# Finer projection pieces and an earlier first projection in attention, with a re-pipelined token loop in the expert layer

A Trainium2 kernel in raw Bass, reviewed for correctness before it was run.

## The reference

~~~python
import numpy as np
import jax
import jax.numpy as jnp
def _softmax(x, axis=-1):
    return jax.nn.softmax(x, axis=axis)
def _gelu(x):
    return jax.nn.gelu(x, approximate=True)
def _silu(x):
    return jax.nn.silu(x)
def _sigmoid(x):
    return jax.nn.sigmoid(x)
def _layernorm(x, axis=-1, eps=1e-05):
    m = jnp.mean(x, axis=axis, keepdims=True)
    v = jnp.var(x, axis=axis, keepdims=True)
    return (x - m) / jnp.sqrt(v + eps)
def _scatter_add(tgt, idx, src, axis=0):
    return tgt.at[idx].add(src)
def _segment_sum(src, seg, n):
    return jax.ops.segment_sum(src, seg, n)
kernel_name = 'mk_seq_preln_d2_jaxref_r4_1a75cc'
def setup_inputs(seed: int=0):
    np.random.seed(seed)
    _w = jnp.asarray
    def _L0_attn_setup():
        import jax, jax.numpy as jnp
        import numpy as np
        DIM = 1024
        N_HEADS = 32
        N_KV_HEADS = 8
        HEAD_DIM = DIM // N_HEADS
        N_REP = N_HEADS // N_KV_HEADS
        THETA = 10000.0
        B, S = (4, 256)
        def _rope_cos_sin(seq_len):
            freqs = 1.0 / THETA ** (jnp.arange(0, HEAD_DIM, 2, dtype=jnp.float32) / HEAD_DIM)
            t = jnp.arange(seq_len, dtype=jnp.float32)
            ang = jnp.outer(t, freqs)
            return (jnp.cos(ang), jnp.sin(ang))
        def _apply_rope(x, cos, sin):
            xr = x[..., 0::2]
            xi = x[..., 1::2]
            c = cos[None, :, None, :]
            s = sin[None, :, None, :]
            out_r = xr * c - xi * s
            out_i = xr * s + xi * c
            return jnp.stack([out_r, out_i], axis=-1).reshape(x.shape)
        key = jax.random.key(seed)
        ks = jax.random.split(key, 5)
        sc = 1.0 / np.sqrt(DIM).astype(np.float32)
        x = jax.random.normal(ks[0], (B, S, DIM), jnp.float32)
        wq = jax.random.normal(ks[1], (DIM, N_HEADS * HEAD_DIM), jnp.float32) * sc
        wk = jax.random.normal(ks[2], (DIM, N_KV_HEADS * HEAD_DIM), jnp.float32) * sc
        wv = jax.random.normal(ks[3], (DIM, N_KV_HEADS * HEAD_DIM), jnp.float32) * sc
        wo = jax.random.normal(ks[4], (N_HEADS * HEAD_DIM, DIM), jnp.float32) * sc
        return {'x': x, 'wq': wq, 'wk': wk, 'wv': wv, 'wo': wo}
    _L0_attn_in = _L0_attn_setup()
    def _L0_ffn_setup():
        import jax, jax.numpy as jnp
        import numpy as np
        N_STREAMS = 4
        DIM = 256
        SINKHORN_ITERS = 50
        SINKHORN_TAU = 0.1
        RMS_EPS = 1.1920929e-07
        def sinkhorn_log(logits, num_iters=SINKHORN_ITERS, tau=SINKHORN_TAU):
            Z = logits / tau
            u0 = jnp.zeros(Z.shape[:-1], Z.dtype)
            v0 = jnp.zeros_like(u0)
            def step(carry, _):
                u, v = carry
                u = -jax.nn.logsumexp(Z + v[..., None, :], axis=-1)
                v = -jax.nn.logsumexp(Z + u[..., :, None], axis=-2)
                return ((u, v), None)
            (u, v), _ = jax.lax.scan(step, (u0, v0), None, length=num_iters)
            return jnp.exp(Z + u[..., :, None] + v[..., None, :])
        key = jax.random.key(seed)
        ks = jax.random.split(key, 6)
        B, T = (4, 512)
        n, C = (N_STREAMS, DIM)
        wd = n * C
        x = jax.random.normal(ks[0], (B, T, wd), dtype=jnp.float32)
        W_res = 0.01 * jax.random.normal(ks[1], (n * n, wd), dtype=jnp.float32)
        W_pre = 0.01 * jax.random.normal(ks[2], (n, wd), dtype=jnp.float32)
        W_post = 0.01 * jax.random.normal(ks[3], (n, wd), dtype=jnp.float32)
        H_res_base = jnp.full((n, n), -0.5, dtype=jnp.float32)
        H_res_base = H_res_base.at[jnp.arange(n), jnp.arange(n)].set(0.0)
        H_pre_base = jnp.zeros((n,), dtype=jnp.float32).at[0].set(1.0)
        H_post_base = jnp.zeros((n,), dtype=jnp.float32)
        gate = jnp.array([5.0], dtype=jnp.float32)
        W_branch = 1.0 / np.sqrt(C) * jax.random.normal(ks[4], (C, C), dtype=jnp.float32)
        return {'x': x, 'W_res': W_res, 'W_pre': W_pre, 'W_post': W_post, 'H_res_base': H_res_base, 'H_pre_base': H_pre_base, 'H_post_base': H_post_base, 'gate': gate, 'W_branch': W_branch}
    _L0_ffn_in = _L0_ffn_setup()
    def _L1_attn_setup():
        import jax, jax.numpy as jnp
        import numpy as np
        HIDDEN = 1024
        NHQ = 32
        NHKV = 8
        HEAD_DIM = HIDDEN // NHQ
        THETA = 10000.0
        def _rope(x, theta_base):
            b, h, s, d = x.shape
            inv_freq = 1.0 / theta_base ** (jnp.arange(0, d, 2, dtype=jnp.float32)[:d // 2] / d)
            freqs = jnp.arange(s, dtype=jnp.float32)[:, None] * inv_freq[None, :]
            cos = jnp.cos(freqs).astype(x.dtype)
            sin = jnp.sin(freqs).astype(x.dtype)
            x1, x2 = (x[..., :d // 2], x[..., d // 2:])
            return jnp.concatenate([x1 * cos - x2 * sin, x2 * cos + x1 * sin], axis=-1)
        key = jax.random.key(seed)
        ks = jax.random.split(key, 5)
        std = 1.0 / np.sqrt(HIDDEN)
        x = jax.random.normal(ks[0], (2, 512, HIDDEN), dtype=jnp.float32)
        Wq = jax.random.normal(ks[1], (HIDDEN, HIDDEN), dtype=jnp.float32) * std
        Wk = jax.random.normal(ks[2], (HIDDEN, NHKV * HEAD_DIM), dtype=jnp.float32) * std
        Wv = jax.random.normal(ks[3], (HIDDEN, NHKV * HEAD_DIM), dtype=jnp.float32) * std
        Wo = jax.random.normal(ks[4], (HIDDEN, HIDDEN), dtype=jnp.float32) * std
        return {'x': x, 'Wq': Wq, 'Wk': Wk, 'Wv': Wv, 'Wo': Wo}
    _L1_attn_in = _L1_attn_setup()
    def _L1_ffn_setup():
        import jax, jax.numpy as jnp
        import numpy as np
        B, S, D, O, E, R = (4, 512, 1024, 1024, 8, 16)
        SCALING = 32.0 / 16.0
        MAX_THRESHOLD = 0.125
        key = jax.random.key(seed)
        ks = jax.random.split(key, 8)
        return {'x': jax.random.normal(ks[0], (B, S, D), jnp.float32), 'W_base': jax.random.normal(ks[1], (O, D), jnp.float32) * (1.0 / np.sqrt(D)), 'b_base': jax.random.normal(ks[2], (O,), jnp.float32) * 0.02, 'W_gate': jax.random.normal(ks[3], (E, D), jnp.float32) * (1.0 / np.sqrt(D)), 'W_thr': jax.random.normal(ks[4], (D,), jnp.float32) * (1.0 / np.sqrt(D)), 'b_thr': jax.random.normal(ks[5], (1,), jnp.float32) * 0.02, 'A_w': jax.random.normal(ks[6], (E, R, D), jnp.float32) * (1.0 / np.sqrt(D)), 'B_w': jax.random.normal(ks[7], (E, O, R), jnp.float32) * (1.0 / np.sqrt(R))}
    _L1_ffn_in = _L1_ffn_setup()
    _d = {'L0_attn_x': _L0_attn_in['x'], 'L0_attn_wq': _L0_attn_in['wq'], 'L0_attn_wk': _L0_attn_in['wk'], 'L0_attn_wv': _L0_attn_in['wv'], 'L0_attn_wo': _L0_attn_in['wo'], 'L0_ffn_W_res': _L0_ffn_in['W_res'], 'L0_ffn_W_pre': _L0_ffn_in['W_pre'], 'L0_ffn_W_post': _L0_ffn_in['W_post'], 'L0_ffn_H_res_base': _L0_ffn_in['H_res_base'], 'L0_ffn_H_pre_base': _L0_ffn_in['H_pre_base'], 'L0_ffn_H_post_base': _L0_ffn_in['H_post_base'], 'L0_ffn_gate': _L0_ffn_in['gate'], 'L0_ffn_W_branch': _L0_ffn_in['W_branch'], 'L1_attn_Wq': _L1_attn_in['Wq'], 'L1_attn_Wk': _L1_attn_in['Wk'], 'L1_attn_Wv': _L1_attn_in['Wv'], 'L1_attn_Wo': _L1_attn_in['Wo'], 'L1_ffn_W_base': _L1_ffn_in['W_base'], 'L1_ffn_b_base': _L1_ffn_in['b_base'], 'L1_ffn_W_gate': _L1_ffn_in['W_gate'], 'L1_ffn_W_thr': _L1_ffn_in['W_thr'], 'L1_ffn_b_thr': _L1_ffn_in['b_thr'], 'L1_ffn_A_w': _L1_ffn_in['A_w'], 'L1_ffn_B_w': _L1_ffn_in['B_w']}
    _x0 = _d['L0_attn_x']
    _d['L0_attn_x'] = jax.random.normal(jax.random.fold_in(jax.random.key(seed), 1), (2, 1024, 1024), dtype=_x0.dtype)
    del _x0
    return _d
def reference(L0_attn_x, L0_attn_wq, L0_attn_wk, L0_attn_wv, L0_attn_wo, L0_ffn_W_res, L0_ffn_W_pre, L0_ffn_W_post, L0_ffn_H_res_base, L0_ffn_H_pre_base, L0_ffn_H_post_base, L0_ffn_gate, L0_ffn_W_branch, L1_attn_Wq, L1_attn_Wk, L1_attn_Wv, L1_attn_Wo, L1_ffn_W_base, L1_ffn_b_base, L1_ffn_W_gate, L1_ffn_W_thr, L1_ffn_b_thr, L1_ffn_A_w, L1_ffn_B_w):
    def _L0_attn_ref(x, wq, wk, wv, wo):
        import jax, jax.numpy as jnp
        import numpy as np
        DIM = 1024
        N_HEADS = 32
        N_KV_HEADS = 8
        HEAD_DIM = DIM // N_HEADS
        N_REP = N_HEADS // N_KV_HEADS
        THETA = 10000.0
        B, S = (4, 256)
        def _rope_cos_sin(seq_len):
            freqs = 1.0 / THETA ** (jnp.arange(0, HEAD_DIM, 2, dtype=jnp.float32) / HEAD_DIM)
            t = jnp.arange(seq_len, dtype=jnp.float32)
            ang = jnp.outer(t, freqs)
            return (jnp.cos(ang), jnp.sin(ang))
        def _apply_rope(x, cos, sin):
            xr = x[..., 0::2]
            xi = x[..., 1::2]
            c = cos[None, :, None, :]
            s = sin[None, :, None, :]
            out_r = xr * c - xi * s
            out_i = xr * s + xi * c
            return jnp.stack([out_r, out_i], axis=-1).reshape(x.shape)
        bsz, seq_len, _ = x.shape
        q = (x @ wq).reshape(bsz, seq_len, N_HEADS, HEAD_DIM)
        k = (x @ wk).reshape(bsz, seq_len, N_KV_HEADS, HEAD_DIM)
        v = (x @ wv).reshape(bsz, seq_len, N_KV_HEADS, HEAD_DIM)
        cos, sin = _rope_cos_sin(seq_len)
        q = _apply_rope(q, cos, sin)
        k = _apply_rope(k, cos, sin)
        k = jnp.repeat(k, N_REP, axis=2)
        v = jnp.repeat(v, N_REP, axis=2)
        scores = jnp.einsum('bqhd,bkhd->bhqk', q, k) / np.float32(np.sqrt(HEAD_DIM))
        mask = jnp.triu(jnp.full((seq_len, seq_len), -jnp.inf, dtype=scores.dtype), k=1)
        scores = scores + mask
        attn = jax.nn.softmax(scores.astype(jnp.float32), axis=-1).astype(q.dtype)
        out = jnp.einsum('bhqk,bkhd->bqhd', attn, v).reshape(bsz, seq_len, N_HEADS * HEAD_DIM)
        return out @ wo
    def _L0_ffn_ref(x, W_res, W_pre, W_post, H_res_base, H_pre_base, H_post_base, gate, W_branch):
        import jax, jax.numpy as jnp
        import numpy as np
        N_STREAMS = 4
        DIM = 256
        SINKHORN_ITERS = 50
        SINKHORN_TAU = 0.1
        RMS_EPS = 1.1920929e-07
        def sinkhorn_log(logits, num_iters=SINKHORN_ITERS, tau=SINKHORN_TAU):
            Z = logits / tau
            u0 = jnp.zeros(Z.shape[:-1], Z.dtype)
            v0 = jnp.zeros_like(u0)
            def step(carry, _):
                u, v = carry
                u = -jax.nn.logsumexp(Z + v[..., None, :], axis=-1)
                v = -jax.nn.logsumexp(Z + u[..., :, None], axis=-2)
                return ((u, v), None)
            (u, v), _ = jax.lax.scan(step, (u0, v0), None, length=num_iters)
            return jnp.exp(Z + u[..., :, None] + v[..., None, :])
        B, T, nC = x.shape
        n = N_STREAMS
        C = nC // n
        x_norm = x * jax.lax.rsqrt(jnp.mean(x * x, axis=-1, keepdims=True) + RMS_EPS)
        H_res_logits = (x_norm @ W_res.T).reshape(B, T, n, n) + H_res_base
        H_pre_logits = x_norm @ W_pre.T + H_pre_base
        H_post_logits = x_norm @ W_post.T + H_post_base
        H_res = sinkhorn_log(H_res_logits)
        H_pre = jax.nn.softmax(H_pre_logits, axis=-1)
        H_post = jax.nn.softmax(H_post_logits, axis=-1)
        g = jax.nn.sigmoid(gate)[0]
        I = jnp.eye(n, dtype=H_res.dtype)
        H_res = (1.0 - g) * I + g * H_res
        x_streams = x.reshape(B, T, n, C)
        x_pre = jnp.einsum('btnc,btn->btc', x_streams, H_pre)
        y = x_pre @ W_branch
        x_mixed = jnp.einsum('btij,btjc->btic', H_res, x_streams)
        y_distributed = jnp.einsum('btc,btn->btnc', y, H_post)
        return (x_mixed + y_distributed).reshape(B, T, nC)
    def _L1_attn_ref(x, Wq, Wk, Wv, Wo):
        import jax, jax.numpy as jnp
        import numpy as np
        HIDDEN = 1024
        NHQ = 32
        NHKV = 8
        HEAD_DIM = HIDDEN // NHQ
        THETA = 10000.0
        def _rope(x, theta_base):
            b, h, s, d = x.shape
            inv_freq = 1.0 / theta_base ** (jnp.arange(0, d, 2, dtype=jnp.float32)[:d // 2] / d)
            freqs = jnp.arange(s, dtype=jnp.float32)[:, None] * inv_freq[None, :]
            cos = jnp.cos(freqs).astype(x.dtype)
            sin = jnp.sin(freqs).astype(x.dtype)
            x1, x2 = (x[..., :d // 2], x[..., d // 2:])
            return jnp.concatenate([x1 * cos - x2 * sin, x2 * cos + x1 * sin], axis=-1)
        b, s, _ = x.shape
        q_per_kv = NHQ // NHKV
        q = (x @ Wq).reshape(b, s, NHQ, HEAD_DIM).transpose(0, 2, 1, 3)
        k = (x @ Wk).reshape(b, s, NHKV, HEAD_DIM).transpose(0, 2, 1, 3)
        v = (x @ Wv).reshape(b, s, NHKV, HEAD_DIM).transpose(0, 2, 1, 3)
        q = _rope(q, THETA)
        k = _rope(k, THETA)
        qg = q.reshape(b, NHKV, q_per_kv, s, HEAD_DIM)
        scores = jnp.einsum('bkgqd,bkmd->bkgqm', qg, k) / np.sqrt(HEAD_DIM)
        causal = jnp.tril(jnp.ones((s, s), dtype=bool))
        scores = jnp.where(causal, scores, -jnp.inf)
        attn = jax.nn.softmax(scores, axis=-1)
        out = jnp.einsum('bkgqm,bkmd->bkgqd', attn, v)
        out = out.reshape(b, NHQ, s, HEAD_DIM).transpose(0, 2, 1, 3).reshape(b, s, HIDDEN)
        return out @ Wo
    def _L1_ffn_ref(x, W_base, b_base, W_gate, W_thr, b_thr, A_w, B_w):
        import jax, jax.numpy as jnp
        import numpy as np
        B, S, D, O, E, R = (4, 512, 1024, 1024, 8, 16)
        SCALING = 32.0 / 16.0
        MAX_THRESHOLD = 0.125
        base = jnp.einsum('bsd,od->bso', x, W_base) + b_base
        xf = x.reshape(-1, D)
        gate = jax.nn.softmax(xf @ W_gate.T, axis=-1)
        thr = jax.nn.sigmoid(xf @ W_thr + b_thr[0]) * MAX_THRESHOLD
        adapted = gate - thr[:, None]
        selected = (adapted >= 0).astype(x.dtype)
        w = adapted * selected
        wsum = jnp.sum(w, axis=-1, keepdims=True)
        wsum = jnp.where(wsum == 0, jnp.ones_like(wsum), wsum)
        w = w / wsum
        h = jnp.einsum('nd,erd->ner', xf, A_w)
        moe = jnp.einsum('ner,ne,eor->no', h, w, B_w) * SCALING
        return base + moe.reshape(base.shape)
    x = L0_attn_x
    x = x + _L0_attn_ref(_layernorm(x, axis=-1), L0_attn_wq, L0_attn_wk, L0_attn_wv, L0_attn_wo)
    x = x + _L0_ffn_ref(_layernorm(x, axis=-1), L0_ffn_W_res, L0_ffn_W_pre, L0_ffn_W_post, L0_ffn_H_res_base, L0_ffn_H_pre_base, L0_ffn_H_post_base, L0_ffn_gate, L0_ffn_W_branch)
    x = x + _L1_attn_ref(_layernorm(x, axis=-1), L1_attn_Wq, L1_attn_Wk, L1_attn_Wv, L1_attn_Wo)
    x = x + _L1_ffn_ref(_layernorm(x, axis=-1), L1_ffn_W_base, L1_ffn_b_base, L1_ffn_W_gate, L1_ffn_W_thr, L1_ffn_b_thr, L1_ffn_A_w, L1_ffn_B_w)
    return x
_drawn_inputs = setup_inputs
def setup_inputs(seed=0):
    import zlib
    import numpy as np
    out = dict(_drawn_inputs(seed))
    spreads = {'L0_ffn_H_post_base': (0.0, 0.8)}
    factors = {'L0_ffn_W_pre': 2.796, 'L1_ffn_b_base': 7.017}
    for name, (base, spread) in spreads.items():
        noise = np.random.default_rng([zlib.crc32(name.encode()), seed]).standard_normal(out[name].shape)
        drawn = base * np.exp(spread * noise) if base else spread * noise
        out[name] = jnp.asarray(drawn.astype(out[name].dtype))
    for name, factor in factors.items():
        out[name] = (out[name] * factor).astype(out[name].dtype)
    return out
~~~

## The kernel before

This version passed the check below.

Parts that the change does not touch are left out, as marked.

~~~python
from contextlib import ExitStack, contextmanager
import numpy as np
import concourse.bass as bass
from concourse import mybir
F32 = mybir.dt.float32
F32R = mybir.dt.float32r
BF16 = mybir.dt.bfloat16
ALU = mybir.AluOpType
ACT = mybir.ActivationFunctionType
AX = mybir.AxisListType
P = 128
B, S, D = 2, 1024, 1024
T = B * S
NT = T // P
ST_ = S // P
KC = D // P
HD = 32
NG = 8
GH = 4
BANK = 512
NQC = S // BANK
NX_BUF = 6
LN_EPS = 1e-5
RMS_EPS = 1.1920929e-07
THETA = 10000.0
MASKED = -1e30
N_WCHUNK = 12
ds = bass.ds
UNITS = [(qc, ki) for qc in range(NQC) for ki in range(4 * qc + 4)]
NU = len(UNITS)
DIAGONAL = [e for e, (qc, ki) in enumerate(UNITS) if ki >= 4 * qc]
CHUNK_END = [e for e, (qc, ki) in enumerate(UNITS) if ki == 4 * qc + 3]
def unit_offset(e):
    qc, ki = UNITS[e]
    return max(0, ki * P - qc * BANK)
def score_uses():
    out = []
    for qt in range(ST_):
        for kc in range(qt // 4 + 1):
            n = min(BANK, (qt + 1) * P - kc * BANK)
            m = BANK // n if BANK % n == 0 else 1
            for h in range(0, GH, m):
                out.append((qt, kc, n, tuple(range(h, h + m)), kc == qt // 4))
    return out
USES = score_uses()
SECOND_HALF = [qt for qt, *_ in USES].index(ST_ // 2)
PIECES = 4
def columns(step):
    what, e, _ = step
    n = BANK - unit_offset(e)
    return 2 * max(n, BANK // 2) if what == "ST" else 4 * n
def iteration(full_s=True, proj=True):
    steps = [[("ST", e + 1, 0), ("ST", e + 1, 1), ("PV", e, 0), ("PV", e, 1)] for e in range(NU)]
    steps[-1] = steps[-1][2:]
    after = {step: [] for unit in steps for step in unit}
    first = []
    if proj:
        first = [("P", 0, 0)]
        for i, step in enumerate(steps[0][:3]):
            after[step] += [("P", 0, i + 1)]
        after[steps[0][0]] += [("WS", 0)]
        after[steps[1][1]] += [("HI", 0)]
        after[steps[2][0]] += [("LO", 0)]
        after[steps[2][0]] += [("WL", 0)]
        after[steps[5][0]] += [("RS", 0)]
        after[steps[10][1]] += [("P", 1, 0)]
        after[steps[10][2]] += [("P", 1, 1), ("RK", 0)]
        after[steps[10][3]] += [("P", 1, 2), ("P", 1, 3)]
    if full_s:
        window = [step for unit in steps[1:10] for step in unit]
        total, done, k = sum(map(columns, window)), 0, 0
        for step in window:
            done += columns(step)
            while k < len(USES) and k * total < done * len(USES) - total // 2:
                after[step] += [("S", k)]
                k += 1
        assert k == len(USES)
        after[steps[10][1]] += [("MT", 0)]
    after[steps[10][1]] += [("NORM", 0)]
    order = [("ST", 0, 0), ("ST", 0, 1)] + ([("HI", 1), ("LO", 1), ("RS", 1)] if full_s else []) + first
    for unit in steps:
        for step in unit:
            order += [step] + after[step]
    return order + [("NORM", 1)]
def prologue():
    order = []
    for p in range(6):
        for c in range(2):
            for i in range(PIECES):
                order += [("P", p, c, i)]
        if p in VALUES:
            order += [("VT", p, 0), ("VT", p, 1)]
    k = 0
    out = []
    for step in order:
        out.append(step)
        if step[0] == "P" and (step[1] == VALUES[1] or step[1:3] == (5, 0)):
            n = 4 if step[3] % 2 == 0 or step[1:4] in ((4, 0, 1), (4, 0, 3)) else 3
            for _ in range(min(n, len(USES) - k)):
                out.append(("S", k))
                k += 1
            if k == len(USES):
                out.append(("MT", 0))
                k += 1
    assert k == len(USES) + 1
    return out
VALUES = (3, 4)
LO_ORDER = (0, 1, 2, 5)
def bank_plan(order, spare=()):
    last, plan, n, held = {}, {}, 0, None
    for step in order:
        what = step[0]
        if what == "P" and step[-1] == 0:
            held = spare[len([k for k in plan if k[0] == "P"]) % len(spare)] if spare else \
                min((0, 1), key=lambda x: last.get(x, -1))
            plan[step[:-1]] = [None, held, last.get(held, -1)]
        if what == "P" and step[-1] == PIECES - 1:
            plan[step[:-1]][0] = n
            last[held], held = n, None
            n += 1
        if what in ("S", "MT", "VT"):
            bank = min((x for x in (0, 1) if x != held), key=lambda x: last.get(x, -1))
            plan[step] = [n, bank, last.get(bank, -1)]
            last[bank] = n
            n += 1
    return plan, n
def attention(nc, sem, layer, x_in, wqkv, cos_in, sin_in, swap, oT_d):
    kT_d = nc.dram_tensor(f"kT_{layer}", (2, B, NG * HD, S), F32, kind="Internal").ap()
    q_d = nc.dram_tensor(f"q_{layer}", (2, 2, P, S), F32, kind="Internal").ap()
    m_d = nc.dram_tensor(f"rowmax_{layer}", (2, GH * ST_, P), F32, kind="Internal").ap()
    scale = 1.0 / float(np.sqrt(np.float32(HD)))
    s = {n: sem(f"a{layer}_{n}") for n in (
        "const", "table", "xl0", "xl1", "xl2", "xl3", "xl4", "xl5", "stats", "pow", "z_ready", "zT_ready", "zT_hi", "zT_evac",
        "wl0", "wl1", "w_hi", "w_ready", "sh_ready", "sh_free", "roped", "q_hi", "q_lo", "v_ready",
        "k_out", "q_out", "qs00", "qs01", "qs10", "qs11", "ks0", "ks1", "mx_ready", "mT_ready", "m_out", "mr0", "mr1", "st_ready",
        "exp_done", "mask_done", "pv_done", "acc_copied", "norm_done", "vg_ready", "os0", "os1",
        "pool_turn", "sp_turn", "pe_turn")}
    x_loaded, w_loaded = [s[f"xl{i}"] for i in range(NX_BUF)], (s["wl0"], s["wl1"])
    max_row, o_stored = (s["mr0"], s["mr1"]), (s["os0"], s["os1"])
    stacked, k_stacked = [[s[f"qs{i}{c}"] for c in range(2)] for i in range(2)], (s["ks0"], s["ks1"])
    QS, KS = 3 * 16, 3 * 16
    ZT0, W0, SH0, R0, E0, PV0, AC0, N0, ST0, DMA0 = 4, 2, 1, 4, 2, 2, 2, 1, 2, 16
    pro, body, body6, body7 = prologue(), iteration(), iteration(proj=False), iteration(False, False)
    plan_pro, U_PRO = bank_plan(pro, spare=(2, 3, 4, 5))
    plan = {id(order): bank_plan(order)[0] for order in (body, body6, body7)}
    U_IT, U_IT6 = bank_plan(body)[1], bank_plan(body6)[1]
    U_BATCH = U_PRO + 6 * U_IT + U_IT6
    RB = 20
    with ExitStack() as ctx:
        def sb(name, shape, dt=F32):
            return ctx.enter_context(nc.sbuf_tensor(f"a{layer}_{name}", shape, dt))
        ident = sb("ident", [P, P])
        identb = sb("identb", [P, P], BF16)
        negmask = sb("negmask", [P, P], BF16)
# ... lines 155 to 169 left out
        vT = sb("vT", [P, S])
        vall = sb("vall", [P, ST_, NG * HD])
        vg = [sb(f"vg{i}", [P, ST_, HD]) for i in range(2)]
        prob = [sb(f"prob{i}", [P, GH, BANK]) for i in range(2)]
        mx = sb("mx", [P, 2, GH * ST_])
        mT = sb("mT", [GH * ST_, P])
        pvs = sb("pvs", [P, BANK])
        dens = sb("dens", [P, BANK])
        oT = [sb(f"oT{i}", [P, BANK]) for i in range(2)]
        pst = ctx.enter_context(nc.psum_tensor(f"a{layer}_pst", [P, 2, 2, BANK], F32))
        psh = ctx.enter_context(nc.psum_tensor(f"a{layer}_psh", [P, 2, BANK], F32))
        ppv = ctx.enter_context(nc.psum_tensor(f"a{layer}_ppv", [P, BANK], F32))
        pden = ctx.enter_context(nc.psum_tensor(f"a{layer}_pden", [P, BANK], F32))
        xbuf = [x[:, :] for x in xin] + [p[:, 2 * i:2 * i + 2, :].rearrange("p h n -> p (h n)")
                                         for p in prob for i in range(2)]
        X_LOADS = [len(range(i, ST_, NX_BUF)) for i in range(NX_BUF)]
        mx_hq = [mx[:, i, :].rearrange("p (h q) -> p h q", q=ST_) for i in range(2)]
        block = ctx.enter_context(nc.Block())
        def bank(i):
            return psh[:, i, :] if i < 2 else pst[:, (i - 2) // 2, i % 2, :]
        def over_groups(b, eng, group):
            u0 = b * U_BATCH + U_PRO
            with eng.Fori(0, NG // 2 - 1) as j:
                for par in range(2):
# ... lines 194 to 197 left out
        def _(sp):
# ... lines 199 to 256 left out
            with sp.Fori(0, B) as b:
                for t in range(ST_):
                    if t == 2:
                        sp.wait_ge(s["pv_done"], PV0 + b * NG * NU)
                    if t >= NX_BUF:
                        sp.wait_ge(s["zT_ready"], ZT0 + (b * ST_ + t - NX_BUF) * 2 + 2)
                    i = t % NX_BUF
                    sp.dma_start(xbuf[i], x_in[ds((b * ST_ + t) * P, P), :]).then_inc(x_loaded[i], 16)
                for p in range(2, 8):
                    load_w(b * N_WCHUNK + p, p, p % 2)
# ... lines 267 to 283 left out
            for par in range(2):
                sp.wait_ge(w_loaded[par], 16 * (B * N_WCHUNK // 2 + 1))
        @block.gpsimd
        def _(pool):
# ... lines 288 to 319 left out
            with pool.Fori(0, B) as b:
                for t in range(ST_):
                    pool.wait_ge(s["stats"], b * ST_ + t + 1)
                    pool.tensor_tensor(mv[t % 2][:, 3:4], mv[t % 2][:, 2:3], nhalf[:, :], ALU.pow)\
                        .then_inc(s["pow"], 1)
# ... lines 325 to 329 left out
        def _(act):
# ... lines 331 to 365 left out
            with act.Fori(0, B) as b:
                for t in range(ST_):
                    for half in range(2):
                        n = 2 * t + half
                        act.wait_ge(s["zT_ready"], ZT0 + b * 2 * ST_ + n + 1)
                        act.activation(xT[0][:, 4 * half:4 * half + 4, t * P:(t + 1) * P],
                                       pst[:, n // 2 % 2, n % 2, :].rearrange("p (k n) -> p k n", n=P),
# ... lines 373 to 386 left out
        def _(dve):
# ... lines 388 to 412 left out
            def max_rows(u, at):
                dve.tensor_tensor(mx_hq[0][:, :, 4:], mx_hq[0][:, :, 4:], mx_hq[1][:, :, 4:], ALU.max)\
                    .then_inc(s["mx_ready"], 1)
                dve.wait_ge(s["sh_ready"], u + 1)
                dve.tensor_copy(mT[:, :], psh[0:GH * ST_, at, 0:P]).then_inc(s["sh_free"], 1)
                dve.drain().then_inc(s["mT_ready"], 1)
            def group(order, b, g, gh, par, u):
                n = b * NG + g
                for step in order:
# ... lines 422 to 437 left out
                    if what == "NORM":
# ... lines 439 to 444 left out
                        dve.tensor_tensor(oT[k][:, :], pvs[:, :], dens[:, :], ALU.mult).then_inc(s["norm_done"], 1)
            dve.drain().then_inc(s["zT_evac"], ZT0)
            dve.drain().then_inc(s["w_ready"], W0)
            dve.drain().then_inc(s["sh_free"], SH0)
# ... lines 449 to 452 left out
            with dve.Fori(0, B) as b:
                for t in range(ST_ + 2):
# ... lines 455 to 463 left out
                    if 1 <= t <= ST_:
                        i, tile = (t - 1) % 2, xbuf[(t - 1) % NX_BUF]
                        dve.wait_ge(s["pow"], b * ST_ + t)
                        dve.tensor_scalar(tile, tile, mv[i][:, 0:1], mv[i][:, 3:4],
                                          ALU.subtract, ALU.mult).then_inc(s["z_ready"], 1)
                    if t >= 2:
                        for half in range(2):
                            n = 2 * (t - 2) + half
                            dve.wait_ge(s["zT_hi"], b * 2 * ST_ + n + 1)
                            at = (slice(None), slice(4 * half, 4 * half + 4), slice((t - 2) * P, (t - 1) * P))
                            dve.tensor_tensor(xT[1][at], pst[:, n // 2 % 2, n % 2, :].rearrange("p (k n) -> p k n", n=P),
                                              xT[0][at].bitcast(F32), ALU.subtract).then_inc(s["zT_evac"], 1)
                for step in pro:
                    what, p = step[:2]
# ... lines 478 to 494 left out
                    if what == "VT":
                        i, at, _ = plan_pro[step]
                        c = step[2]
                        dve.wait_ge(s["sh_ready"], b * U_BATCH + i + 1)
                        dve.tensor_copy(vall[:, 4 * c:4 * c + 4, (p - VALUES[0]) * P:(p - VALUES[0] + 1) * P],
                                        bank(at).rearrange("p (k n) -> p k n", n=P)).then_inc(s["sh_free"], 1)
# ... lines 501 to 504 left out
                    if what == "MT":
                        i, at, _ = plan_pro[step]
                        dve.drain()
                        dve.wait_ge(s["m_out"], DMA0 + b * NG * 16)
                        max_rows(b * U_BATCH + i, at)
                over_groups(b, dve, group)
        @block.tensor
        def _(pe):
            def project(n, u, where, par, c, piece):
                _, at, prev = where
                if piece == 0:
                    pe.wait_ge(s["w_ready"], W0 + n + 1)
                    pe.wait_ge(s["sh_free"], SH0 + u + prev + 1)
                passes = [(k, a, x) for k in range(KC) for a, x in ((0, 0), (0, 1), (1, 0))]
                step = len(passes) // PIECES
                for i in range(piece * step, (piece + 1) * step):
                    k, a, x = passes[i]
                    mm = pe.matmul(bank(at), w[par][a][:, k, :], xT[x][:, k, c * BANK:(c + 1) * BANK],
                                   start=(i == 0), stop=(i == len(passes) - 1))
                if piece == PIECES - 1:
                    mm.then_inc(s["sh_ready"], 1)
            def row_scores(u, where, par, k):
                _, at, prev = where
                qt, kc, n, heads, last = USES[k]
                pe.wait_ge(s["sh_free"], SH0 + u + prev + 1)
                for i, h in enumerate(heads):
                    mm = pe.matmul(psh[:, at, i * n:(i + 1) * n], qst[par][0:96, h, qt * P:(qt + 1) * P],
                                   kst[par][0:96, kc * BANK:kc * BANK + n], start=True, stop=not last,
                                   skip_group_check=True)
                    if last:
                        mm = pe.matmul(psh[:, at, (i + 1) * n - P:(i + 1) * n], identb[:, :], negmask[:, :],
                                       start=False, stop=True, skip_group_check=True)
                mm.then_inc(s["sh_ready"], 1)
            def transpose_max(n, u, where):
                _, at, prev = where
                pe.wait_ge(s["mx_ready"], n + 1)
                pe.wait_ge(s["sh_free"], SH0 + u + prev + 1)
                pe.transpose(psh[0:GH * ST_, at, 0:P], mx[:, 0, :], ident[:, :]).then_inc(s["sh_ready"], 1)
            def group(order, b, g, gh, par, u):
                n = b * NG + g
                for step in order:
                    what, k = step[:2]
                    if what == "P":
                        project(b * N_WCHUNK + g + 6, u, plan[id(order)][step[:-1]], par, k, step[-1])
                    if what == "S":
                        if k == 0:
                            pe.wait_ge(k_stacked[1 - par], (b * 4 + gh + par + 1) * KS)
                        if k in (0, SECOND_HALF):
                            pe.wait_ge(stacked[1 - par][int(k > 0)], (b * 4 + gh + par + 1) * QS)
                        row_scores(u, plan[id(order)][step], 1 - par, k)
                    if what == "MT":
                        transpose_max(n + 1, u, plan[id(order)][step])
                    if what == "ST":
                        qc, ki = UNITS[k]
                        half = step[2]
                        off = min(unit_offset(k), BANK // 2)
                        if k == 0 and half == 0:
                            pe.wait_ge(max_row[par], (b * 4 + gh + 1) * 16)
                        pe.wait_ge(s["exp_done"], (n * NU + k) * 2 + half + 1)
# ... lines 564 to 568 left out
                    if what == "PV":
# ... lines 570 to 572 left out
                        if part == 0:
                            if k == 0:
                                pe.wait_ge(s["vg_ready"], n + 1)
                            if k in DIAGONAL:
                                pe.wait_ge(s["mask_done"], n * len(DIAGONAL) + DIAGONAL.index(k) + 1)
                            else:
                                pe.wait_ge(s["exp_done"], E0 + (n * NU + k) * 2 + 2)
                            if ki == 0:
                                pe.wait_ge(s["acc_copied"], (n * 2 + qc) * 2 + 2)
                        acc, lhs = ((ppv, vg[par][:, ki, :]), (pden, ones[:, :]))[part]
                        for h in range(GH):
                            mm = pe.matmul(acc[h * HD:(h + 1) * HD, off:], lhs, prob[k % 2][:, h, off:],
                                           start=(ki == 0), stop=(ki == 4 * qc + 3), skip_group_check=True)
                        if part == 1:
                            mm.then_inc(s["pv_done"], 1)
            pe.wait_ge(s["const"], 1)
            pe.sem_inc(s["zT_ready"], ZT0)
            pe.sem_inc(s["pv_done"], PV0)
            pe.sem_inc(s["st_ready"], ST0)
            with pe.Fori(0, B) as b:
                pe.wait_ge(s["exp_done"], E0 + b * NG * NU * 2)
                for t in range(ST_):
                    pe.wait_ge(s["z_ready"], b * ST_ + t + 1)
                    for half in range(2):
                        n = 2 * t + half
                        pe.wait_ge(s["zT_evac"], b * 2 * ST_ + n + 1)
                        for k in range(4):
                            tr = pe.transpose(pst[:, n // 2 % 2, n % 2, k * P:(k + 1) * P],
                                              xbuf[t % NX_BUF][:, (4 * half + k) * P:(4 * half + k + 1) * P], ident[:, :])
                        tr.then_inc(s["zT_ready"], 1)
                pe.wait_ge(s["zT_evac"], ZT0 + (b + 1) * 2 * ST_)
                for step in pro:
                    what, p = step[:2]
                    u = b * U_BATCH
                    if what == "P":
                        project(b * N_WCHUNK + p, u, plan_pro[step[:-1]], p % 2, step[2], step[3])
                    if what == "VT":
                        _, at, prev = plan_pro[step]
                        c = step[2]
                        if c == 0:
                            pe.wait_ge(s["roped"], R0 + (b * N_WCHUNK + p) * 2 + 2)
                        pe.wait_ge(s["sh_free"], SH0 + u + prev + 1)
                        for k in range(4):
                            tr = pe.transpose(psh[:, at, k * P:(k + 1) * P],
                                              vT[:, (4 * c + k) * P:(4 * c + k + 1) * P], ident[:, :])
                        tr.then_inc(s["sh_ready"], 1)
                    if what == "S":
                        if p == 0:
                            pe.wait_ge(k_stacked[0], (b * 4 + 1) * KS)
                        if p in (0, SECOND_HALF):
                            pe.wait_ge(stacked[0][int(p > 0)], (b * 4 + 1) * QS)
                        row_scores(u, plan_pro[step], 0, p)
                    if what == "MT":
                        transpose_max(b * NG, u, plan_pro[step])
                pe.wait_ge(s["sh_free"], SH0 + b * U_BATCH + U_PRO)
                pe.sem_inc(s["pe_turn"], 1)
                over_groups(b, pe, group)
def output_projection(nc, sem, layer, oT_d, wo, x_in, x_out):
# ... lines 631 to 635 left out
    TURNS = NT // 4
    with ExitStack() as ctx:
        def sb(name, shape, dt=F32):
            return ctx.enter_context(nc.sbuf_tensor(f"o{layer}_{name}", shape, dt))
# ... lines 640 to 644 left out
        pout = ctx.enter_context(nc.psum_tensor(f"o{layer}_pout", [P, 2, 2, BANK], F32))
        block = ctx.enter_context(nc.Block())
        @block.sync
        def _(sp):
# ... lines 649 to 654 left out
            for i in range(2):
                sp.sem_inc(stored[i], DMA0)
            load_w(0)
            load_o(0, 0)
# ... lines 659 to 672 left out
            with sp.Fori(0, TURNS - 1) as j:
                turn(j, True)
            turn(TURNS - 1, False)
            for i in range(2):
                sp.wait_ge(stored[i], DMA0 + 16 * NT // 2)
# ... lines 678 to 739 left out
NS = 4
C = D // NS
NL = NS * NS + 2 * NS
SINKHORN_ITERS = 50
TAU = 0.1
def mixing_layer(nc, sem, oT_d, wo, x_in, w24, base24, gate, w_branch, x_out):
# ... lines 746 to 752 left out
    HALF = NS // 2
    with ExitStack() as ctx:
        def sb(name, shape, dt=F32):
            return ctx.enter_context(nc.sbuf_tensor(f"h_{name}", shape, dt))
# ... lines 757 to 784 left out
        pout = ctx.enter_context(nc.psum_tensor("h_pout", [P, 2, BANK], F32))
        pz = ctx.enter_context(nc.psum_tensor("h_pz", [P, 2, BANK], F32))
        plg = ctx.enter_context(nc.psum_tensor("h_plg", [P, 2, BANK], F32))
        ppre = ctx.enter_context(nc.psum_tensor("h_ppre", [P, BANK], F32))
        py = ctx.enter_context(nc.psum_tensor("h_py", [P, BANK], F32))
# ... lines 790 to 851 left out
        def _(act):
# ... lines 853 to 862 left out
            def copy_logits(t, par):
                act.wait_ge(s["logit"], LG0 + t + 1)
                act.activation(tile(lg, t), plg[:, par, 0:NL], ACT.Copy).then_inc(s["read"], 1)
            act.drain().then_inc(s["zT"], ZT0)
            act.drain().then_inc(s["read"], RD0)
            act.drain().then_inc(s["preT"], PT0)
            act.drain().then_inc(s["y"], Y0)
            for k in range(KC):
                act.wait_ge(w_loaded[k], 16)
                act.activation(w[:, 0, k, :], wraw[k], ACT.Copy).then_inc(s["w_hi"], 1)
                if k == 0:
                    o_hi(0, 0, 0)
            def turn(t, j, par, first, last):
                if not last:
                    o_hi(t + 1, j + par, 1 - par)
# ... lines 878 to 923 left out
        def _(dve):
# ... lines 925 to 931 left out
            for k in range(KC):
# ... lines 933 to 935 left out
                if k == 0:
                    o_lo(0, 0)
            def turn(t, j, par, first, last):
                if not last:
                    o_lo(t + 1, 1 - par)
# ... lines 941 to 1007 left out
            dve.wait_ge(s["e_out"], 4)
            def normalise(axis):
                dve.drain()
                dve.tensor_reduce(r64[:, :, :], lines(m, axis), AX.X, ALU.add)
# ... lines 1012 to 1045 left out
        def _(pe):
            def project(t, par):
                pe.wait_ge(s["o_lo"], L0 + t + 1)
                for half in range(2):
# ... lines 1050 to 1063 left out
            def logits(t, par):
                pe.wait_ge(s["read"], t + 1)
                pe.wait_ge(s["zT"], ZT0 + 2 * t + 2)
                for k in range(KC):
                    mm = pe.matmul(plg[:, par, 0:NL], zT[par][:, k, :], w24_sb[:, k, :],
# ... lines 1069 to 1087 left out
            pe.wait_ge(s["small"], 64)
            def turn(t, j, par, first, last):
                if not (first and par == 0):
                    project(t, par)
# ... lines 1092 to 1127 left out
NE, NR = 8, 16
ER = NE * NR
NX = 256
SCALING = 32.0 / 16.0
MAX_THRESHOLD = 0.125
N_RAW = 2 + KC + 1
def expert_ffn(nc, sem, x_in, w_base, w_small, w_b, bias, b_thr, x_out):
# ... lines 1135 to 1141 left out
    TURNS = NT // 4
    with ExitStack() as ctx:
        def sb(name, shape, dt=F32):
            return ctx.enter_context(nc.sbuf_tensor(f"e_{name}", shape, dt))
# ... lines 1146 to 1164 left out
        pz = ctx.enter_context(nc.psum_tensor("e_pz", [P, 2, BANK], F32))
        pex = ctx.enter_context(nc.psum_tensor("e_pex", [P, 2, BANK], F32))
        pout = ctx.enter_context(nc.psum_tensor("e_pout", [P, 2, 2, BANK], F32))
        block = ctx.enter_context(nc.Block())
        W = [(w_small[k * P:(k + 4) * P, :].rearrange("(k p) n -> p k n", p=P), 4,
# ... lines 1170 to 1179 left out
        def _(sp):
# ... lines 1181 to 1194 left out
            for q in range(2, 4):
                load_x(q, q, 0)
            def turn(j, last):
                for q in range(4):
                    sp.wait_ge(s["done"], DN0 + (j * 4 + q) * 2 + 2)
                    sp.dma_start(x_out[ds((j * 4 + q) * P, P), :], x[q][:, :]).then_inc(stored[q], 16)
                    if not last:
# ... lines 1202 to 1206 left out
        def _(pool):
# ... lines 1208 to 1221 left out
            rstd(1, 1)
            def turn(j, last):
                for q in range(4):
                    if last and q == 3:
                        continue
                    add_bias(j * 4 + q + 1, (q + 1) % 4)
                    if not (last and q == 2):
                        rstd(j * 4 + q + 2, q % 2)
            turns(pool, turn)
        @block.scalar
        def _(act):
# ... lines 1233 to 1242 left out
            def experts(t, par):
                act.wait_ge(s["g_in"], t + 1)
                act.activation(ge[:, :], lg[:, :], ACT.Exp).then_inc(s["g_exp"], 1)
                act.wait_ge(s["hwT_ready"], t + 1)
                act.activation(hwT[0][:, :], pex[:, par, NX:NX + P], ACT.Copy).then_inc(s["hw_hi"], 1)
            def turn(j, last):
                for q in range(4):
                    if not (last and q == 3):
                        part_hi(j * 4 + q + 1, (q + 1) % 2)
                    experts(j * 4 + q, q % 2)
            turns(act, turn)
        @block.vector
        def _(dve):
            dve.drain().then_inc(s["zT_lo"], ZT0)
            dve.drain().then_inc(s["hw_lo"], HL0)
            dve.drain().then_inc(s["done"], DN0)
            def statistics(t, par, q, jq):
                dve.wait_ge(x_loaded[q], jq * 16 + 16)
# ... lines 1261 to 1265 left out
                dve.tensor_scalar(mv[par][:, 2:3], mv[par][:, 1:2], LN_EPS, None, ALU.add).then_inc(s["stats"], 1)
            def normalise(t, par, q):
                dve.wait_ge(s["pow"], t + 1)
                dve.wait_ge(s["zT_ready"], 2 * t + 2 + 2)
# ... lines 1270 to 1277 left out
            def experts(t, par):
                logits = pex[:, par, ER:ER + NE + 1]
                dve.wait_ge(s["ex"], t + 1)
                dve.tensor_reduce(nmx[:, :], logits[:, 0:NE], AX.X, ALU.max)
# ... lines 1282 to 1300 left out
                dve.tensor_tensor(sc[:, 4:5], sc[:, 4:5], sc[:, 5:6], ALU.add)
                dve.drain()
                dve.reciprocal(sc[:, 6:7], sc[:, 4:5])
                dve.drain()
                dve.tensor_scalar(ge[:, 0:NE], ge[:, 0:NE], sc[:, 6:7], SCALING, ALU.mult, ALU.mult)
                dve.drain()
                dve.tensor_tensor(hw[:, :].rearrange("p (e r) -> p e r", r=NR),
                                  pex[:, par, 0:ER].rearrange("p (e r) -> p e r", r=NR),
                                  ge[:, 0:NE].unsqueeze(2).broadcast_to([P, NE, NR]), ALU.mult).then_inc(s["hw"], 1)
            def expert_lo(t, par):
                dve.wait_ge(s["hw_hi"], t + 1)
                dve.tensor_tensor(hwT[1][:, :], pex[:, par, NX:NX + P], hwT[0][:, :].bitcast(F32), ALU.subtract)\
                    .then_inc(s["hw_lo"], 1)
            def finish(t, par, q):
                dve.wait_ge(s["xb"], t + 1)
                for half in range(2):
                    cols = slice(half * BANK, (half + 1) * BANK)
                    dve.wait_ge(s["out"], 2 * t + half + 1)
                    dve.tensor_tensor(x[q][:, cols], x[q][:, cols], pout[:, par, half, :], ALU.add)\
                        .then_inc(s["done"], 1)
            statistics(0, 0, 0, 0)
            normalise(0, 0, 0)
            statistics(1, 1, 1, 0)
            part_lo(0, 0)
            for i, (_, n, dst) in enumerate(W):
                dve.wait_ge(s["w_hi"], i + 1)
                dve.tensor_tensor(dst[1], wraw[i][:, :].rearrange("p (k n) -> p k n", k=n), dst[0].bitcast(F32),
                                  ALU.subtract).then_inc(s["w_lo"], 1)
            dve.wait_ge(s["small"], 32)
            def turn(j, last):
                for q in range(4):
                    t, par = j * 4 + q, q % 2
                    if not (last and q == 3):
                        normalise(t + 1, 1 - par, (q + 1) % 4)
                    if not (last and q >= 2):
                        dve.drain()
                        statistics(t + 2, par, (q + 2) % 4, j + (q + 2) // 4)
                    experts(t, par)
                    if not (last and q == 3):
                        part_lo(t + 1, 1 - par)
                    expert_lo(t, par)
                    finish(t, par, q)
            turns(dve, turn)
        @block.tensor
        def _(pe):
            THREE = ((0, 0), (0, 1), (1, 0))
            def transposes(t):
                pe.wait_ge(s["z"], t + 1)
                for half in range(2):
                    pe.wait_ge(s["zT_lo"], 2 * t + half + 1)
                    for k in range(4):
                        tr = pe.transpose(pz[:, half, k * P:(k + 1) * P],
                                          z[:, (4 * half + k) * P:(4 * half + k + 1) * P], ident[:, :])
                    tr.then_inc(s["zT_ready"], 1)
            def products(t, par, first=False):
                pe.wait_ge(s["zT_lo"], ZT0 + 2 * t + 2)
                pe.wait_ge(s["hw_lo"], t + 1)
                if first:
                    pe.wait_ge(s["w_lo"], 2)
                n = 0
                for k in range(KC):
                    for a, b in THREE:
                        mm = pe.matmul(pex[:, par, 0:NX], zT[par][a][:, k, :], wsmall[b][:, k, :],
                                       start=(n == 0), stop=(n == 3 * KC - 1))
                        n += 1
                mm.then_inc(s["ex"], 1)
                for half in range(2):
                    pe.wait_ge(s["done"], 2 * t + half + 1)
                    n = 0
                    for k in range(KC):
                        if first and half == 0:
                            pe.wait_ge(s["w_lo"], 2 + k + 1)
                        for a, b in THREE:
                            pe.matmul(pout[:, par, half, :], zT[par][a][:, k, :],
                                      wbase[b][:, k, half * BANK:(half + 1) * BANK], start=(n == 0), stop=False)
                            n += 1
                if first:
                    pe.wait_ge(s["w_lo"], N_RAW)
                pe.wait_ge(s["hw"], t + 1)
                pe.transpose(pex[:, par, NX:NX + P], hw[:, :], ident[:, :]).then_inc(s["hwT_ready"], 1)
                pe.wait_ge(s["hw_lo"], HL0 + t + 1)
                for half in range(2):
                    for n, (a, b) in enumerate(THREE):
                        mm = pe.matmul(pout[:, par, half, :], hwT[a][:, :], wexp[b][:, half * BANK:(half + 1) * BANK],
                                       start=False, stop=(n == 2))
                    mm.then_inc(s["out"], 1)
            pe.wait_ge(s["const"], 1)
            pe.sem_inc(s["zT_ready"], ZR0)
            transposes(0)
            def turn(j, last, first=False):
                for q in range(4):
                    if not (last and q == 3):
                        transposes(j * 4 + q + 1)
                    products(j * 4 + q, q % 2, first and q == 0)
            turn(0, False, True)
            with pe.Fori(1, TURNS - 1) as j:
                turn(j, False)
            turn(TURNS - 1, True)
@contextmanager
def stage(nc):
    taken = []
    def sem(name):
        taken.append(nc.alloc_semaphore(name))
        return taken[-1]
    yield sem
    nc.clear_and_free_semaphores(taken)
    nc.all_engine_barrier()
def build(nc, x, wqkv, rope, wo, ffn0, ffn1, out):
    def scratch(name, shape):
        return nc.dram_tensor(name, shape, F32, kind="Internal").ap()
    x2, x3 = (scratch(f"x{i}", (T, D)) for i in (2, 3))
    oT_d = [scratch(f"oT_{i}", (NG, P, NT, P)) for i in range(2)]
    swaps = [[i ^ 1 for i in range(HD)], [(i + HD // 2) % HD for i in range(HD)]]
    with stage(nc) as sem:
        attention(nc, sem, 0, x, wqkv[0], *rope[0], swaps[0], oT_d[0])
    with stage(nc) as sem:
        mixing_layer(nc, sem, oT_d[0], wo[0], x, *ffn0, x2)
    with stage(nc) as sem:
# ... lines 1419 to 1423 left out
def rope_tables(pair_of, sign_of):
# ... lines 1425 to 1427 left out
    return np.tile(cos, (GH, 1)), np.tile(sin, (GH, 1))
def qkv_layout(wk, wv, wq):
    w = np.concatenate([wk, wq[:, :P], wv, wq[:, P:]], axis=1).reshape(KC, P, N_WCHUNK, P).transpose(2, 1, 0, 3)
    return np.concatenate([w, w[:2]], axis=0)
def laid_out(a):
# ... lines 1433 to 1437 left out
    small = np.concatenate([a["L1_ffn_A_w"].reshape(ER, D), a["L1_ffn_W_gate"], a["L1_ffn_W_thr"][None, :],
                            np.zeros((NX - ER - NE - 1, D), np.float32)], axis=0)
    out = {
        "x": a["L0_attn_x"].reshape(T, D),
# ... lines 1442 to 1460 left out
def kernel(**inputs):
    import concourse.bacc as bacc
    from concourse.bass_utils import run_bass_kernel_spmd
    nc = bacc.Bacc("TRN2", target_bir_lowering=False, num_devices=1)
    arrays = laid_out({n: np.asarray(v) for n, v in inputs.items()})
    aps = {n: nc.dram_tensor(f"in_{n}", v.shape, F32, kind="ExternalInput").ap() for n, v in arrays.items()}
    out = nc.dram_tensor("out", (T, D), F32, kind="ExternalOutput").ap()
# ... lines 1468 to 1471 left out
~~~

## The change

The change keeps the tensor engine busy where it used to wait. In attention, each projection is cut into eight pieces instead of four. The first projection of a batch starts once the first four token tiles are transposed, accumulating in a `psh` bank while the remaining transposes use `pst`, and the row-score steps are spread evenly over the later projection pieces. In the expert layer, normalisation runs one tile further ahead, the next tile's transposes follow the small product, and the transpose of `hw` moves into the base product so that its evacuation overlaps the remaining matmuls.

~~~diff
--- before.py
+++ after.py
@@ -43,9 +43,9 @@
                 out.append((qt, kc, n, tuple(range(h, h + m)), kc == qt // 4))
     return out
 USES = score_uses()
 SECOND_HALF = [qt for qt, *_ in USES].index(ST_ // 2)
-PIECES = 4
+PIECES = 8
 def columns(step):
     what, e, _ = step
     n = BANK - unit_offset(e)
     return 2 * max(n, BANK // 2) if what == "ST" else 4 * n
@@ -54,19 +54,20 @@
     steps[-1] = steps[-1][2:]
     after = {step: [] for unit in steps for step in unit}
     first = []
     if proj:
-        first = [("P", 0, 0)]
+        quarter = lambda c, i: [("P", c, k) for k in range(i * PIECES // 4, (i + 1) * PIECES // 4)]
+        first = quarter(0, 0)
         for i, step in enumerate(steps[0][:3]):
-            after[step] += [("P", 0, i + 1)]
+            after[step] += quarter(0, i + 1)
         after[steps[0][0]] += [("WS", 0)]
         after[steps[1][1]] += [("HI", 0)]
         after[steps[2][0]] += [("LO", 0)]
         after[steps[2][0]] += [("WL", 0)]
         after[steps[5][0]] += [("RS", 0)]
-        after[steps[10][1]] += [("P", 1, 0)]
-        after[steps[10][2]] += [("P", 1, 1), ("RK", 0)]
-        after[steps[10][3]] += [("P", 1, 2), ("P", 1, 3)]
+        after[steps[10][1]] += quarter(1, 0)
+        after[steps[10][2]] += quarter(1, 1) + [("RK", 0)]
+        after[steps[10][3]] += quarter(1, 2) + quarter(1, 3)
     if full_s:
         window = [step for unit in steps[1:10] for step in unit]
         total, done, k = sum(map(columns, window)), 0, 0
         for step in window:
@@ -89,31 +90,30 @@
             for i in range(PIECES):
                 order += [("P", p, c, i)]
         if p in VALUES:
             order += [("VT", p, 0), ("VT", p, 1)]
-    k = 0
-    out = []
+    out, k, n = [], 0, 0
     for step in order:
         out.append(step)
-        if step[0] == "P" and (step[1] == VALUES[1] or step[1:3] == (5, 0)):
-            n = 4 if step[3] % 2 == 0 or step[1:4] in ((4, 0, 1), (4, 0, 3)) else 3
-            for _ in range(min(n, len(USES) - k)):
+        if step[0] == "P" and (4, 0) <= step[1:3] <= (5, 0):
+            n += 1
+            while k * S_STEPS < n * len(USES) and k < len(USES):
                 out.append(("S", k))
                 k += 1
-            if k == len(USES):
+            if n == S_STEPS:
                 out.append(("MT", 0))
-                k += 1
-    assert k == len(USES) + 1
+    assert k == len(USES)
     return out
+S_STEPS = 3 * PIECES - 4
 VALUES = (3, 4)
 LO_ORDER = (0, 1, 2, 5)
 def bank_plan(order, spare=()):
     last, plan, n, held = {}, {}, 0, None
     for step in order:
         what = step[0]
         if what == "P" and step[-1] == 0:
-            held = spare[len([k for k in plan if k[0] == "P"]) % len(spare)] if spare else \
-                min((0, 1), key=lambda x: last.get(x, -1))
+            done = len([k for k in plan if k[0] == "P"])
+            held = spare[done % len(spare)] if spare and done else min((0, 1), key=lambda x: last.get(x, -1))
             plan[step[:-1]] = [None, held, last.get(held, -1)]
         if what == "P" and step[-1] == PIECES - 1:
             plan[step[:-1]][0] = n
             last[held], held = n, None
@@ -599,10 +599,17 @@
                         for k in range(4):
                             tr = pe.transpose(pst[:, n // 2 % 2, n % 2, k * P:(k + 1) * P],
                                               xbuf[t % NX_BUF][:, (4 * half + k) * P:(4 * half + k + 1) * P], ident[:, :])
                         tr.then_inc(s["zT_ready"], 1)
+                    if t >= ST_ // 2:
+                        if t == ST_ // 2:
+                            pe.wait_ge(s["zT_evac"], ZT0 + b * 2 * ST_ + ST_)
+                        for i in range(2 * PIECES // ST_):
+                            project(b * N_WCHUNK, b * U_BATCH, plan_pro["P", 0, 0], 0, 0,
+                                    (t - ST_ // 2) * 2 * PIECES // ST_ + i)
                 pe.wait_ge(s["zT_evac"], ZT0 + (b + 1) * 2 * ST_)
-                for step in pro:
+                pe.sem_inc(s["pe_turn"], 1)
+                for step in pro[PIECES:]:
                     what, p = step[:2]
                     u = b * U_BATCH
                     if what == "P":
                         project(b * N_WCHUNK + p, u, plan_pro[step[:-1]], p % 2, step[2], step[3])
@@ -1321,24 +1328,25 @@
             statistics(0, 0, 0, 0)
             normalise(0, 0, 0)
             statistics(1, 1, 1, 0)
             part_lo(0, 0)
+            normalise(1, 1, 1)
             for i, (_, n, dst) in enumerate(W):
                 dve.wait_ge(s["w_hi"], i + 1)
                 dve.tensor_tensor(dst[1], wraw[i][:, :].rearrange("p (k n) -> p k n", k=n), dst[0].bitcast(F32),
                                   ALU.subtract).then_inc(s["w_lo"], 1)
             dve.wait_ge(s["small"], 32)
             def turn(j, last):
                 for q in range(4):
                     t, par = j * 4 + q, q % 2
-                    if not (last and q == 3):
-                        normalise(t + 1, 1 - par, (q + 1) % 4)
                     if not (last and q >= 2):
                         dve.drain()
                         statistics(t + 2, par, (q + 2) % 4, j + (q + 2) // 4)
                     experts(t, par)
                     if not (last and q == 3):
                         part_lo(t + 1, 1 - par)
+                    if not (last and q >= 2):
+                        normalise(t + 2, par, (q + 2) % 4)
                     expert_lo(t, par)
                     finish(t, par, q)
             turns(dve, turn)
         @block.tensor
@@ -1351,9 +1359,9 @@
                     for k in range(4):
                         tr = pe.transpose(pz[:, half, k * P:(k + 1) * P],
                                           z[:, (4 * half + k) * P:(4 * half + k + 1) * P], ident[:, :])
                     tr.then_inc(s["zT_ready"], 1)
-            def products(t, par, first=False):
+            def products(t, par, last=False, first=False):
                 pe.wait_ge(s["zT_lo"], ZT0 + 2 * t + 2)
                 pe.wait_ge(s["hw_lo"], t + 1)
                 if first:
                     pe.wait_ge(s["w_lo"], 2)
@@ -1363,8 +1371,10 @@
                         mm = pe.matmul(pex[:, par, 0:NX], zT[par][a][:, k, :], wsmall[b][:, k, :],
                                        start=(n == 0), stop=(n == 3 * KC - 1))
                         n += 1
                 mm.then_inc(s["ex"], 1)
+                if not last:
+                    transposes(t + 1)
                 for half in range(2):
                     pe.wait_ge(s["done"], 2 * t + half + 1)
                     n = 0
                     for k in range(KC):
@@ -1373,12 +1383,13 @@
                         for a, b in THREE:
                             pe.matmul(pout[:, par, half, :], zT[par][a][:, k, :],
                                       wbase[b][:, k, half * BANK:(half + 1) * BANK], start=(n == 0), stop=False)
                             n += 1
+                        if half == 1 and k == KC - 3:
+                            pe.wait_ge(s["hw"], t + 1)
+                            pe.transpose(pex[:, par, NX:NX + P], hw[:, :], ident[:, :]).then_inc(s["hwT_ready"], 1)
                 if first:
                     pe.wait_ge(s["w_lo"], N_RAW)
-                pe.wait_ge(s["hw"], t + 1)
-                pe.transpose(pex[:, par, NX:NX + P], hw[:, :], ident[:, :]).then_inc(s["hwT_ready"], 1)
                 pe.wait_ge(s["hw_lo"], HL0 + t + 1)
                 for half in range(2):
                     for n, (a, b) in enumerate(THREE):
                         mm = pe.matmul(pout[:, par, half, :], hwT[a][:, :], wexp[b][:, half * BANK:(half + 1) * BANK],
@@ -1388,11 +1399,9 @@
             pe.sem_inc(s["zT_ready"], ZR0)
             transposes(0)
             def turn(j, last, first=False):
                 for q in range(4):
-                    if not (last and q == 3):
-                        transposes(j * 4 + q + 1)
-                    products(j * 4 + q, q % 2, first and q == 0)
+                    products(j * 4 + q, q % 2, last and q == 3, first and q == 0)
             turn(0, False, True)
             with pe.Fori(1, TURNS - 1) as j:
                 turn(j, False)
             turn(TURNS - 1, True)
~~~

## The check

The check is the build for the chip, then a run in the instruction-level simulator with its race detector on. The run must end, and the outputs must be finite and agree with the reference within bounds. The ways it can end:

A. it passes
B. a data race: two accesses to the same memory (SBUF, PSUM or DRAM) that nothing orders, a PSUM bank conflict among them
C. a semaphore race: a wait that different increments can meet, or an increment or clear that is not ordered with a wait and can change what the wait sees
D. deadlock or hang: instructions wait on each other for ever, whether the build finds the cycle, the simulator stops, or the run times out
E. NaN or inf turns up in an output or on the way
F. wrong values: finite, but they differ from the reference by more than the check allows
G. a read of memory that was never written or still holds another tile's data, or an access out of bounds
H. the build refuses the kernel: no space, an operand or instruction that the hardware rules do not allow, or a check of the builder such as low-precision accumulation
I. the chip stops the program with an error

## The review, before the run

**Early projection, data.** `project` for `("P",0,0)` reads `xT[x][:, k, 0:512]`, which is tiles 0..3. It waits for `ZT0 + b*2*ST_ + ST_`, meaning eight halves evacuated. DVE increments `zT_evac` only after `zT_hi`, so both the hi and lo parts are covered. Pieces are `2*(t-4)+i`, so 0..7 each run once, and `pro[PIECES:]` drops exactly those eight steps. With 24 passes, each piece holds 3.

ACT and DVE write columns 512..1023 meanwhile. The strided ranges interleave, but the bytes are disjoint. The passing version already has ACT writing one tile's columns while DVE reads a neighbouring tile's, so exact overlap tracking is implied.

**Early projection, progress.** At t=4 PE needs the lo part of tile 3. DVE does that in its trip t=5, after normalising tile 4, and needs only transposes already issued. `w_ready` for chunk 0 must not come from the later `pro` loop. `WS` in group g follows the first pieces of chunk g+6, so it has to prepare chunk g+7. Group 5 therefore prepares the next batch's chunk 0, and the first one is prepared before the loop. The loads agree: chunks 2..7 in the prologue, plus two wrapped chunks in `qkv_layout`. The code that prepares chunk 0 is not shown.

**Banks.** `("P",0,0)` takes bank 0 with prev −1, so it waits for every free of earlier batches. `("P",0,1)` takes bank 3, after the full `zT_evac` wait. `VT 3` takes bank 1, then bank 0 with prev 0. The index n stays 0 for the first projection, so `sh_ready` and `sh_free` keep their order. The open group in `psh` and the transposes in `pst` are in different 2 KiB zero regions (the Trainium skill, "PSUM — Partial Sum Buffer").

**Prologue order.** `USES` has 38 entries and `S_STEPS` is 20. All 38 are issued by n=20, and `MT` follows once, after `("P",5,0,3)`. `SECOND_HALF` is 11 and falls after piece 6 of 8, the same point as 3 of 4 before. In `iteration`, the quarters keep their places and the bank held during `MT` is unchanged.

**`pe_turn`.** It gains a second increment per batch. A hidden waiter on it would wake early. The visible use, a wait followed by an increment just before a loop, looks like a carrier for the wait, but this cannot be confirmed from the shown lines.

**Expert layer, `z` and `mv`.** The waits imply ZR0=4, ZT0=2, HL0=2 and DN0=4. `normalise(t+2)` waits for `zT_ready` 2t+8, which is `transposes(t+1)` complete, so the single `z` is safe. Normalisations number 2+14=16, matching the transposes. `mv[par]` is rewritten by `statistics(t+4)` two turns after its read. Pool's `rstd(t+2)` needs `statistics(t+2)`, which is first in the same DVE turn.

**Expert layer, cycle hunt.**
- PE issues `ex(t)`, then `transposes(t+1)`, whose `z` came in DVE turn t−1.
- ACT then does `part_hi(t+1)` and the Exp; DVE finishes `experts(t)` and raises `hw`.
- PE transposes `hw` after k=5 of half 1. ACT raises `hw_hi`, DVE raises `hw_lo`, and PE finishes. No edge points backwards.
- At start, `normalise(1)` needs `transposes(0)` and `pow` 2, neither of which needs a weight.

**Expert layer, reuse.** `zT[1-par]` is rewritten only after `transposes(t+1)`, which PE issues after all of `products(t-1)`. `hw` is rewritten after `expert_lo(t-1)`, hence after its transpose. `pex[:, par]` is guarded by `hw_lo >= t+1`, and the `hw` transpose by `hw`, which DVE's last read of the small product in that bank raises. `pout` is guarded by `done`. The moved transpose interrupts an open group in another bank, as it did before.

**Numerics and space.** Products and accumulation order are the same; no new buffers.

Least trusted: the early `project` call, with its hidden `w_ready` producer and the extra `pe_turn`.

A 86%, B 4%, C 2%, D 5%, E 0.5%, F 1%, G 0.5%, H 1%, I 0%.

Forecast: A.

## The result

The version passed the check.

## Which parts matter

Each of these was run through the same check:

- the change without its part at lines 114 to 604 (from `held = spare[len([k for k in plan if k[0] == "P"]) % len(spare)] if sp`) of the kernel before: passed the check
- the change without its part at lines 1367 to 1394 (from `for half in range(2):`) of the kernel before: read memory that it had not written, or went out of bounds ("RuntimeError: Attempt to read data for sbuf tensor e_wbase_lo (id: 158) accessed memory that's potentially conflicting with /   - o1_oraw1 (line 646, ")

## Why

**Expert layer: the run that decides.** With the part at lines 1367 to 1394 left out, the kernel read `e_wbase_lo` while its bytes still belonged to `o1_oraw1`. That part holds the inserted `transposes(t + 1)`, the moved `hw` transpose and the new call in `turn`. The new signature, `def products(t, par, last=False, first=False)`, lies above the range and stayed.

The restored call `products(j * 4 + q, q % 2, first and q == 0)` then binds its third value to `last`. `first` is always False, so every `if first` wait on `w_lo` disappears, `pe.wait_ge(s["w_lo"], 2 + k + 1)` among them. PE reaches `wbase[1]` before DVE has written it. That is a reading of the code, and it matches the tensor the tool names.

The full version passes `last and q == 3, first and q == 0`, so both values bind correctly and the waits stand. The run shows that the signature and its call belong together. It does not show that the new place of the transposes is needed.

**Expert layer: order of the new pipeline.** The waits fit ZR0=4, ZT0=2 and HL0=2; the defining lines are not shown.
- `z` has one buffer. `normalise(t + 2, ...)` waits for `zT_ready` 2t+8, so `transposes(t+1)` has finished reading.
- In PE code order, `transposes(t + 1)` comes before the wait on `hw_lo` for `HL0 + t + 1`. In DVE code order, `part_lo(t+1)` comes before `expert_lo(t)`, which raises `hw_lo`. With the transposes after that wait, ACT would sit at `part_hi(t+1)` waiting for those transposes, DVE in `experts(t)` waiting for ACT's Exp, and PE at its wait on `hw` (not run).
- `normalise(1, 1, 1)` before the weight loop supplies the second `z`. Without it, `transposes(1)` would wait for ever (not run).
- The moved `hw` transpose runs once per call of `products`, since `half == 1 and k == KC - 3` holds once. It follows the wait on `hw`, which DVE's last read of the small product in that `pex` bank raises. The small product's group there is closed, and the open group lies in `pout`.

**Attention: early projection.** The version without the part at lines 114 to 604 passed, so the early start is optional. The same run shows that `PIECES = 8` and the new spread of row scores hold without it.

With it, the explicit wait matters. At t=4 the transposes of the second half wait for `zT_evac` b*16+10, which with ZT0=4 promises six halves. Columns 0 to 511 need eight, and `ZT0 + b * 2 * ST_ + ST_` asks for eight. Without it, nothing in the lines shown orders the two pieces issued at t=4, which read k of 0 and 1, against the writes of tile 3's first half (not run). DVE raises the eighth in its trip t=5, which needs from PE only work already issued.

`spare and done` sends the first projection to `psh` bank 0. The old rule gives bank 2, which is `pst[:, 0, 0, :]`. The transposes of t=6 write there while the group is open, so its partial sums would be spoiled (not run). Left out together, the two edits are also consistent.

Each of t=4 to 7 issues two pieces, 0 to 7 in all, and `pro[PIECES:]` drops exactly those.

**Prologue.** `USES` has 38 entries, and 38 are issued by n=20, where `MT` follows once.

**Not settled.** The producer of `w_ready` for chunk 0 is in lines left out. The kernel passes with one `pe_turn` increment per batch and with two, so a second increment does no harm here. What it is for is not shown. No run tests the DVE reordering alone.

## On a chip

A pass in the simulator does not time the kernel, so whether the shorter gaps on PE gain anything is open; nothing shown measures it. The Trainium skill, "PSUM — Partial Sum Buffer", says that the chip does not arbitrate two engines in one bank and quadrant but raises an error, so the waits that keep PE and the readers of `pst`, `psh` and `pex` apart must hold under real timing too.

## The review in hindsight

The forecast was right. The deciding step was the cycle hunt in the expert layer: it followed `ex(t)`, `transposes(t+1)`, `part_hi(t+1)`, `hw`, `hw_hi` and `hw_lo` in order and found no backward edge. The check that the first projection leaves `pst` for bank 0 was as important, because the old plan would have put it in a bank the transposes still use.

It named the early `project` call as least trusted. The run without that part passes and so does the run with it, so no fault shows there.

There is one real gap. The review never mentions that `last` was inserted before `first` in the signature of `products`, whose old caller passed `first` by position. The waits on `w_lo` hang on that binding, and the reduced run broke in just the way that dropping them would explain. Comparing the `def` line with the call in `turn` would have closed it in one line. The claim that each base product still waits for its weights was left implicit.

## What to carry to other kernels

When a parameter is inserted before an existing one, check every positional call: a flag that guards waits can turn False without any error at the call, and the run may then read memory not yet written. When work is moved earlier, count what the waits already in place guarantee there, and check which bank the work now occupies while earlier users are still active. A failing run with one part left out may show only that two edits belong together, so work out which lines remained before drawing a conclusion.
